# A change to a kernel

A Trainium2 kernel in raw Bass. Each change is traced through the code before it is run; then its result is given, and at the end why.

## The inputs

From the reference program:

~~~python
kernel_name = 'mk_conv_attn_hybrid_d2_conv_nhwc512_r4_eaf68a'
~~~

The reference program's inputs, by name, type and shape:

~~~text
x: float32 [16, 16, 16, 128]
L0_conv_w_qkv: float32 [1536, 128]
L0_conv_pos_embedding: float32 [15, 15]
L0_conv_w_out: float32 [128, 512]
L0_conv_b_out: float32 [128]
L1_attn_w_qkv: float32 [128, 384]
L1_attn_b_qkv: float32 [384]
L1_attn_w_out: float32 [128, 128]
L1_attn_b_out: float32 [128]
L1_ffn_router_w: float32 [8, 128]
L1_ffn_router_b: float32 [8]
L1_ffn_fc1_w: float32 [8, 512, 128]
L1_ffn_fc1_b: float32 [8, 512]
L1_ffn_fc2_w: float32 [8, 128, 256]
L1_ffn_fc2_b: float32 [8, 128]
~~~

## The kernel

This version passes the check below. Parts that the changes do not touch are left out, as marked.

~~~python
import numpy as np
import concourse.bass as bass
from concourse import mybir
from contextlib import ExitStack
B, C = 16, 128
TOK = 256
NTOK = B * TOK
H0, D0 = 16, 32
NCH = H0 * D0 // 128
WIN = 64
NWIN = TOK // WIN
H1, D1 = 8, 16
# ... lines 13 to 15 left out
E, HID, TOPK = 8, 256, 2
NFC = E * HID // 128
GRP = 512
NGRP = NTOK // GRP
PBUFS = 4
AU, BU = 4, 8
GU = 10
SCALE0 = D0 ** -0.5
SCALE1 = C ** -0.5
EPS = 1e-5
LOOP_FROM, LOOP_TO = 4, 14
# ... lines 27 to 32 stand in the diff
    def cols(self, width):
        return bass.ds(self.j * width, width)
def wait(eng, sem, value):
    if isinstance(value, int) and value <= 0:
        return
    eng.wait_ge(sem, value)
# ... lines 39 to 62 left out
def hybrid_kernel(nc, x_tok, x_ch, w0, wo0, bo0, pos, mask, ident_d, gmat_d, sel_d, iota_d,
# ... lines 64 to 67 left out
    with ctx:
        def sb(name, shape, dt=f32):
            return ctx.enter_context(nc.sbuf_tensor(name, shape, dt))
# ... lines 71 to 74 left out
        ident = sb("ident", [128, 128])
# ... lines 76 to 88 left out
        rws = sb("rws", [C, E])
        rbs = sb("rbs", [128, 2, E])
        xch = sb("xch", [C, NTOK])
        res2 = xch
        tnx = sb("tnx", [C, NTOK])
        logit = sb("logit", [128, 2 * B, E])
# ... lines 95 to 100 stand in the diff
            kbd0 = [sf(f"kbd0_{p}", [128, NCH, 4, TOK]) for p in range(2)]
            q0 = sf("q0", [128, 2, NCH, TOK])
            v0 = sf("v0", [128, 2, NWIN, H0 // 2, 2, D0])
        f1s = sb("f1s", [C, 2 * NFC * 128])
        f1h = sb("f1h", [C, 2 * NFC * 128], f32r)
        f2s = sb("f2s", [128, NFC, C])
        f1l = sb("f1l", [C, 2 * NFC * 128], f32r)
# ... lines 108 to 110 left out
        def sa_(name, shape, dt=f32):
            return attention.enter_context(nc.sbuf_tensor(name, shape, dt))
# ... lines 113 to 118 left out
        gst = sa_("gst", [C, B, 6])
        gmv = sa_("gmv", [C, B, 2])
# ... lines 121 to 126 stand in the diff
        kst0 = sa_("kst0", [128, NCH, TOK])
        o0 = sa_("o0", [128, NCH, TOK])
        w0s = o0[:, :, :].rearrange("p a b -> p (a b)")
        xt = sa_("xt", [128, 2, 2, C])
# ... lines 131 to 148 stand in the diff
        rca = sa_("rca", [128, 2, 8])
# ... lines 150 to 156 left out
        sel = sb("sel", [128, E, 128], f32r)
        f2bst = sb("f2bst", [128, C], f32r)
        mx8 = sb("mx8", [128, 2 * B, 8])
        ix8 = sb("ix8", [128, 2 * B, 8], u32)
        ixf = sb("ixf", [128, 2 * B, 8])
        rdel = sb("rdel", [128, 2 * B, 1])
        rexp = sb("rexp", [128, 2 * B, 1])
        rden = sb("rden", [128, 2 * B, 1])
        wt1 = sb("wt1", [128, 2 * B, 1])
        wt2 = sb("wt2", [128, 2 * B, 1])
        cwa = sb("cwa", [128, 2 * B, E])
        cwb = sb("cwb", [128, 2 * B, E])
        cws = sb("cws", [128, 2 * B, E])
        cwt = sb("cwt", [128, NTOK], f32r)
        tgh, tgl = [sb("tgh0", [C, GRP], f32r)], [sb("tgl0", [C, GRP], f32r)]
        sels = sb("sels", [128, E, 128])
# ... lines 173 to 185 left out
        pG, pM, pSA, pSB, pTA, pTB, pOA, pOB = (bank(n) for n in ("pG", "pM", "pSA", "pSB", "pTA", "pTB", "pOA", "pOB"))
# ... lines 187 to 192 left out
        d_f1, d_f2, d_f = sem("d_f1"), sem("d_f2"), sem("d_f")
        d_sel = sem("d_sel")
# ... lines 195 to 200 left out
        g_mm, g_ev = sem("g_mm"), sem("g_ev")
        k0_dma = [sem("k0_dma0"), sem("k0_dma1")]
        sa_mm, sa_add, sa_max, sa_sub, sa_exp, sa_sum, sa_rcp, sa_nrm = (
            sem(n) for n in ("sa_mm", "sa_add", "sa_max", "sa_sub", "sa_exp", "sa_sum", "sa_rcp", "sa_nrm"))
        ta_mm, ta_ev, oa_mm, oa_ev = (sem(n) for n in ("ta_mm", "ta_ev", "oa_mm", "oa_ev"))
        sb_mm, sb_max, sb_exp, sb_rcp, sb_nrm = (sem(n) for n in ("sb_mm", "sb_max", "sb_exp", "sb_rcp", "sb_nrm"))
        tb_mm, tb_ev, ob_mm, ob_ev = (sem(n) for n in ("tb_mm", "tb_ev", "ob_mm", "ob_ev"))
# ... lines 208 to 212 left out
        m_v, m_vev, m_tb, m_ctr, r_ctr = (sem(n) for n in ("m_v", "m_vev", "m_tb", "m_ctr", "r_ctr"))
        r_o, r_t, r_st, r_ag, r_eps, r_pow, r_tn, r_T, r_f, r_x, r_lg, r_lgev = (
            sem(n) for n in ("r_o", "r_t", "r_st", "r_ag", "r_eps", "r_pow", "r_tn", "r_T", "r_f", "r_x",
                             "r_lg", "r_lgev"))
        c_f1h, c_f1l, c_tgh, c_tgl, c_sel, c_b2z, c_b2h, c_b2l, c_cwz, c_f2h, c_f2l = (
            sem(n) for n in ("c_f1h", "c_f1l", "c_tgh", "c_tgl", "c_sel", "c_b2z", "c_b2h", "c_b2l", "c_cwz", "c_f2h", "c_f2l"))
        q_max, q_ix, q_ixf, q_d, q_exp, q_den, q_w1, q_w2, q_a, q_b, q_am, q_bm, q_cw = (
            sem(n) for n in ("q_max", "q_ix", "q_ixf", "q_d", "q_exp", "q_den", "q_w1", "q_w2", "q_a", "q_b",
                             "q_am", "q_bm", "q_cw"))
        ct_mm, ct_hi, ct_lo = sem("ct_mm"), sem("ct_hi"), sem("ct_lo")
        e_cw, e_h1, e_h2, e_sil, e_gat, e_act, e_ahi, e_alo, e_y = (
            sem(n) for n in ("e_cw", "e_h1", "e_h2", "e_sil", "e_gat", "e_act", "e_ahi", "e_alo", "e_y"))
        y_ev, y_T, y_add = sem("y_ev"), sem("y_T"), sem("y_add")
# ... lines 226 to 231 left out
        def peeled(i):
            return [Image(i + lag, (i + lag) // 2, (i + lag) % 2) if 0 <= i + lag < B else None for lag in LAGS]
        def looped(it, p):
            first = LOOP_FROM + p
            return [Image(it * 2 + (first + lag), it + (first + lag) // 2, (first + lag) % 2) for lag in LAGS]
        def pipeline(eng, iteration, after=None):
            for i in range(-2, LOOP_FROM):
                iteration(*peeled(i))
                if after is not None:
                    after(i)
# ... lines 242 to 251 stand in the diff
            with eng.Fori(0, (NGRP - 4) // 2) as it:
                for p in range(2):
                    group(it * 2 + (3 + p), it + (3 + p) // 2, (3 + p) % 2, True)
            group(NGRP - 1, (NGRP - 1) // 2, (NGRP - 1) % 2, True)
            group(NGRP, NGRP // 2, NGRP % 2, False)
        def pieces(c):
            e, hc = c // 2, c % 2
# ... lines 259 to 264 stand in the diff
            return J.j * GU + use - (1 if isinstance(J.j, int) and J.j < 2 else 0)
# ... lines 266 to 268 left out
        def _(sp):
# ... lines 270 to 289 left out
            sp.dma_start(rws[:, :], rw).then_inc(d_c1, 16)
            sp.dma_start(rbs[:, :, :], rb.partition_broadcast(128)).then_inc(d_c1, 16)
            sp.dma_start(f1bs[:, :], f1b).then_inc(d_f, 16)
            sp.dma_start(f2bs[0:E, :], f2b).then_inc(d_f, 16)
# ... lines 294 to 300 stand in the diff
                    wait(sp, g_ev, G.j * GU + (chunk_use(NCH - 1) + 1))
                    if isinstance(G.j, int) and G.j < 2:
                        sp.wait_ge(z_kv[G.j], 1)
                    for h in range(4):
                        sp.dma_start(kbd0[G.par][32 * h:32 * h + 32, :, h, :],
                                     kst0[32 * h:32 * h + 32, :, :]).then_inc(k0_dma[G.par], 16)
                if A is not None:
                    sp.dma_start(xt[:, A.par, :, :],
                                 xt_v[:, bass.ds(A.j, 1), :, :].rearrange("p b s c -> p (b s) c"))\
                      .then_inc(xt_dma[A.par], 16)
                if M is not None:
                    wait(sp, m_klo, M.j + 1)
                    if isinstance(M.j, int) and M.j < 2:
                        sp.wait_ge(z_k1, M.j + 1)
                    for h in range(8):
                        rows = slice(D1 * h, D1 * h + D1)
                        sp.dma_start(kbd1[M.par][rows, :, :, h % 4, :].bitcast(f32), kst1[rows, :, :, :].bitcast(f32))\
                          .then_inc(k1_dma[M.par], 16)
            def after(i):
                if i == B - 1:
                    sp.wait_ge(sa_mm, (B - 1) * AU)
                    sp.dma_start(f1s[:, :], f1).then_inc(d_f1, 16)
                if i == B:
                    sp.wait_ge(sa_mm, B * AU)
                    sp.dma_start(f2s[:, :, :], f2.rearrange("p (j d) -> p j d", d=C)).then_inc(d_f2, 16)
                    sp.wait_ge(m_v, B)
                    sp.dma_start(sels[:, :, :], sel_d.rearrange("p (e c) -> p e c", e=E)).then_inc(d_sel, 16)
# ... lines 328 to 335 left out
        def _(pool):
            pool.memset(half[:, :], -0.5).then_inc(z_half, 1)
            pool.wait_ge(z_half, 1)
            def group_roots(part):
                t = slice(GN_PARTS[part].start, GN_PARTS[part].stop)
                pool.wait_ge(gn_eps, part + 1)
# ... lines 342 to 348 stand in the diff
                    pool.memset(kbd0[0][:, :, :, :], 0.0)
# ... lines 350 to 356 stand in the diff
                        pool.wait_ge(xt_dma[M.par], M.half * 16 + 16)
                        pool.tensor_tensor(xt[:, M.par, :, :], xt[:, M.par, :, :], bo0s[:, :, :],
                                           ALU.add).then_inc(m_xb, 1)
# ... lines 360 to 398 left out
                    if X is not None and n == 0:
# ... lines 400 to 403 left out
                        pool.wait_ge(x_c, X.j + 1)
                        pool.tensor_tensor(xns[:, :], xns[:, :], grs[:, X.cols(1)].to_broadcast([C, TOK]),
                                           ALU.mult).then_inc(x_s, 1)
                    if X is not None and n == 4:
# ... lines 408 to 422 stand in the diff
                        wait(pool, e_y, g * 16 + (c - 5))
                        pool.tensor_tensor(actl[:, k % 4, :], act[:, k % 4, :], acth[:, k % 4, :].bitcast(f32),
                                           ALU.subtract).then_inc(e_alo, 1)
            ffn(pool, group)
        @block.scalar
        def _(a):
# ... lines 429 to 431 left out
            a.wait_ge(d_w0, 16)
# ... lines 433 to 439 stand in the diff
                        if n == 0:
                            wait(a, k0_dma[(G.par + 1) % 2],
                                 (G.half + G.par) * 64 if not isinstance(G.j, int) or G.j > 0 else 0)
                        a.activation(kst0[:, n, :], projection(G, chunk_use(n))[:, 0:TOK], ACT.Copy).then_inc(g_ev, 1)
                    else:
                        wait(a, sa_mm, (G.j - 1) * AU)
                        if isinstance(G.j, int) and G.j < 2:
# ... lines 447 to 453 stand in the diff
                        a.activation(v1[:, Bm.par, :, :], pM[:, :].rearrange("p (a b) -> p a b", a=2),
                                     ACT.Copy).then_inc(m_vev, 1)
                    for J, pr in values_made(G, A, n):
                        a.wait_ge(g_mm, J.j * GU + (value_use(pr) + 1))
# ... lines 458 to 460 left out
                        for w in range(2):
                            for half_ in range(2):
                                last = a.activation(
# ... lines 464 to 509 left out
                    if A is not None and n % 2 == 1:
                        u = n // 2
                        a.wait_ge(sa_sub, A.j * AU + (u + 1))
                        a.activation(pa[:, u % 2, :, :], pa[:, u % 2, :, :], ACT.Exp).then_inc(sa_exp, 1)
# ... lines 514 to 521 stand in the diff
                        wait(a, sb_rcp, Bm.j * BU + (n + 1 - PBUFS))
                        wait(a, tb_mm, Bm.j * BU + (n + 1 - PBUFS))
                        for qc in range(2):
                            last = a.activation(pb[:, b, qc, :], (pSB, pSA)[n % 2][:, qc * TOK:(qc + 1) * TOK], ACT.Exp,
# ... lines 526 to 529 left out
                    for J, k in steps_back(Bm, R, n, 2):
                        wait(a, tb_mm, J.j * BU + (k + 1))
                        wait(a, ob_mm, J.j * BU + (k - 1))
                        a.activation(ptb[:, k % 2, :, :], pTB[:, :].rearrange("p (a b) -> p a b", a=2),
                                     ACT.Copy).then_inc(tb_ev, 1)
                    if G is not None and n % 2 == 0:
                        keys_or_queries(n)
                    for J, u in turned(A, M, n):
# ... lines 538 to 551 stand in the diff
                    a.activation(w1s[:, 0:QK1], w1s[:, 0:QK1], ACT.Copy, scale=SCALE1).then_inc(c_w1s, 1)
# ... lines 553 to 582 stand in the diff
                for c in range(16 if main else 5):
# ... lines 584 to 589 left out
                    if (main and c >= 2) or (c < 2 and not first):
# ... lines 591 to 593 left out
                        a.activation(acth[:, k % 4, :], act[:, k % 4, :], ACT.Copy).then_inc(e_ahi, 1)
# ... lines 595 to 602 stand in the diff
                        a.activation(yt[:, :], (pOA, pOB)[1 - par][:, :], ACT.Copy).then_inc(y_ev, 1)
                    if c == 8 and main and not (isinstance(g, int) and g == NGRP - 1):
                        wait(a, e_h2, g * 16)
                        a.activation(tgh[1 - par][:, :], tnx[:, bass.ds(g * GRP + GRP, GRP)],
# ... lines 607 to 609 left out
        def _(v):
# ... lines 611 to 644 left out
            for pr in range(2):
                for ky in range(8):
                    last = v.tensor_tensor(bias0[:, pr, :, ky], posr[:, :, 7 - ky], masks[:, pr, :, ky], ALU.add)
            last.then_inc(c_bias, 1)
# ... lines 649 to 665 stand in the diff
                        for g in range(2):
                            last = v.scalar_tensor_tensor(kst1[:, 1, g, :], pM[:, g * TOK:(g + 1) * TOK],
                                                          bk1s[:, g:g + 1], kst1[:, 0, g, :].bitcast(f32),
                                                          ALU.add, ALU.subtract)
                        last.then_inc(m_klo, 1)
                    if M is not None and n == 7:
                        v.wait_ge(m_qhi, M.j + 1)
                        for g in range(2):
                            last = v.scalar_tensor_tensor(q1[64:, M.par, g, :], pM[64:, g * TOK:(g + 1) * TOK],
                                                          bq1x[64:, g:g + 1], q1[64:, M.par, g, :].bitcast(f32),
                                                          ALU.add, ALU.subtract)
                        last.then_inc(m_qlo, 1)
# ... lines 678 to 684 stand in the diff
                        v.wait_ge(m_xb, M.j + 1)
                        wait(v, m_tb, M.j)
                        v.tensor_tensor(t1[:, :, :], pM[:, 0:TOK].rearrange("p (s c) -> p s c", s=2),
                                        xt[:, M.par, :, :], ALU.add).then_inc(m_t, 1)
                        v.wait_ge(m_t, M.j + 1)
                        for s in range(2):
                            last = v.bn_stats(st1[:, s, :], t1[:, s, :])
# ... lines 692 to 740 left out
                    if R is not None and n == 5:
                        v.wait_ge(r_t, R.j + 1)
                        for s in range(2):
                            last = v.bn_stats(st2[:, s, :], t2[:, s, :])
                        last.then_inc(r_st, 1)
                        v.wait_ge(r_st, R.j + 1)
                        v.tensor_scalar(res2[:, R.cols(TOK)], t2[:, :, :].rearrange("p s c -> p (s c)"),
                                        1.0, None, ALU.mult)
                        for s in range(2):
                            last = v.bn_aggr(mv2[:, s, :], st2[:, s, :])
# ... lines 751 to 820 stand in the diff
                    if main:
# ... lines 822 to 826 left out
                    if (main and c > 0) or (c == 0 and not first):
# ... lines 828 to 831 left out
                        v.tensor_tensor(act[:, k % 4, :], gat[:, k % 4, :], (pG, pM)[(k // 2) % 2][:, :],
                                        ALU.mult).then_inc(e_act, 1)
                    if first and c in (1, 3):
                        h = slice((c // 2) * NFC // 2, (c // 2 + 1) * NFC // 2)
# ... lines 836 to 843 stand in the diff
                            v.wait_ge(y_dma[1 - par], (gh - 1 + par) * 16)
                        v.tensor_tensor(yo[:, 1 - par, :], (pOA, pOB)[1 - par][:, :],
                                        res2[:, bass.ds(g * GRP - GRP, GRP)], ALU.add).then_inc(y_add, 1)
                    if c == 9 and main and not (isinstance(g, int) and g == NGRP - 1):
# ... lines 848 to 852 left out
        def _(pe):
# ... lines 854 to 857 left out
            def group_means(part):
                images = GN_PARTS[part]
                pe.wait_ge(gn_e2, part + 1)
                pe.matmul(pOB[:, 2 * images.start:2 * images.stop], gmat[:, :],
                          gmv[:, images.start:images.stop, :].rearrange("p b t -> p (b t)"),
# ... lines 863 to 869 stand in the diff
                        if isinstance(G.j, int) and G.j == 0:
                            pe.wait_ge(c_w0l, 1)
                        if isinstance(G.j, int) and G.j == 1:
                            pe.wait_ge(gn_cp, 1)
                            group_means(1)
                    wait(pe, g_ev, projection_read(G, chunk_use(n)))
# ... lines 876 to 882 stand in the diff
                            pe.wait_ge(k1_dma[Bm.par], Bm.half * 128 + 128)
                        wait(pe, sb_exp, Bm.j * BU + (n - 1))
                        if A is not None and n % 2 == 1:
                            pe.wait_ge(sa_add, A.j * AU + (n // 2 + 1))
                        for qc in range(2):
                            for part in range(2):
                                mm = pe.matmul((pSB, pSA)[n % 2][:, qc * TOK:(qc + 1) * TOK],
# ... lines 890 to 960 left out
                    if M is not None and n == 2:
# ... lines 962 to 966 left out
                        for s in range(2):
                            for c in range(NCH):
                                mm = pe.matmul(pM[:, s * C:(s + 1) * C], o0[:, c, s * 128:(s + 1) * 128],
                                               wo0s[:, c, :], start=(c == 0), stop=(c == NCH - 1))
                        mm.then_inc(m_o, 1)
                    if R is not None and n == 4:
                        pe.wait_ge(ob_ev, R.j + 1)
                        if A is not None:
                            pe.wait_ge(oa_ev, A.j * AU + 1)
                        else:
                            pe.wait_ge(oa_ev, B * AU)
# ... lines 978 to 984 stand in the diff
                        pe.wait_ge(m_tn, M.j + 1)
                        for s in range(2):
                            mm = pe.transpose(pM[:, s * 128:(s + 1) * 128], tn1[:, s, :], ident[:, :])
# ... lines 988 to 1000 left out
                    if M is not None and n == 7:
                        pe.wait_ge(m_qlo, M.j + 1)
                        for s in range(2):
                            mm = split_product(pM[:, s * TOK:(s + 1) * TOK], t1h[:, s * 128:(s + 1) * 128],
                                               t1l[:, s * 128:(s + 1) * 128], w1h[:, 2 * QK1:], w1l[:, 2 * QK1:])
                        mm.then_inc(m_v, 1)
                    if R is not None and n == 6:
                        pe.wait_ge(r_tn, R.j + 1)
# ... lines 1009 to 1015 stand in the diff
                        if Bm is not None:
# ... lines 1017 to 1024 stand in the diff
                        pr = n // NCH
                        if isinstance(G.j, int) and G.j == 0:
                            pe.wait_ge(c_wvl, 1)
# ... lines 1028 to 1052 stand in the diff
                    if main:
                        if c % 2 == 0:
# ... lines 1055 to 1070 left out
                    if (main and c >= 4) or (c < 4 and not first):
                        k = (c - 4) % 16
                        y = (pOA, pOB)[par if c >= 4 else 1 - par]
                        pe.wait_ge(e_alo, g * 16 + (c - 3))
                        if first and k in (0, 8):
# ... lines 1076 to 1094 stand in the diff
                            mm = pe.transpose((pOA, pOB)[1 - par][:, s * 128:(s + 1) * 128],
                                              yt[:, s * 128:(s + 1) * 128], ident[:, :])
                        mm.then_inc(y_T, 1)
# ... lines 1098 to 1116 left out
    sel = np.zeros((128, E, 128), np.float32)
    for e in range(E):
        sel[[e, 32 + e], e, :] = 1.0
    iota = np.tile(np.arange(E, dtype=np.float32), (128, 1))
# ... lines 1121 to 1162 left out
~~~

## The check

Each version is built for the chip and then run in the instruction-level simulator with its race detector on. The run must end, and the outputs must be finite and agree with the reference within bounds. A version can fail by a data race, a semaphore race, a deadlock, NaN or inf, wrong values, a read of memory that it has not written, or a refusal by the build. The simulator fills memory that was never written with NaN and refuses most reads of bytes that still belong to an earlier tile.

## Change 1, to the kernel above

~~~diff
--- before.py
+++ after.py
@@ -27,6 +27,7 @@
 C0_DMAS, C1_DMAS, F_DMAS = 3 * 16, 8 * 16, 5 * 16
 GN_FIRST = B // 4
 EARLY = 12
+LAST_STEPS = 3
 class Image:
     def __init__(self, j, half, par):
         self.j, self.half, self.par = j, half, par
@@ -95,6 +96,11 @@
         f1bs = sb("f1bs", [128, 2 * NFC])
         f2bs = sb("f2bs", [128, C])
         iota = sb("iota", [128, E])
+        o1 = sb("o1", [128, 2, TOK])
+        t1b = sb("t1b", [128, 2, 2, C])
+        t2 = sb("t2", [128, 2, C])
+        st2, mv2, rs2, tn2 = sb("st2", [128, 2, 6]), sb("mv2", [128, 2, 2]), sb("rs2", [128, 2]), sb("tn2", [128, 2, C])
+        t2f = sb("t2f", [C, TOK])
         with ExitStack() as first:
             def sf(name, shape):
                 return first.enter_context(nc.sbuf_tensor(name, shape, f32))
@@ -121,6 +127,7 @@
         gsum = sa_("gsum", [C, B, 2])
         gsq = sa_("gsq", [C, B])
         grs = sa_("grs", [C, B])
+        st1, mv1, rs1, tn1 = sa_("st1", [128, 2, 6]), sa_("mv1", [128, 2, 2]), sa_("rs1", [128, 2]), sa_("tn1", [128, 2, C])
         xns = sa_("xns", [C, TOK])
         xnh = sa_("xnh", [C, 2, TOK], f32r)
         xnl = sa_("xnl", [C, 2, TOK], f32r)
@@ -131,18 +138,10 @@
         t1 = sa_("t1", [128, 2, C])
         t1h = sa_("t1h", [C, TOK], f32r)
         t1l = sa_("t1l", [C, TOK], f32r)
-        t1b = sa_("t1b", [128, 2, 2, C])
-        t2 = sa_("t2", [128, 2, C])
-        st1, st2 = sa_("st1", [128, 2, 6]), sa_("st2", [128, 2, 6])
-        mv1, mv2 = sa_("mv1", [128, 2, 2]), sa_("mv2", [128, 2, 2])
-        tn1, tn2 = sa_("tn1", [128, 2, C]), sa_("tn2", [128, 2, C])
-        rs1, rs2 = sa_("rs1", [128, 2]), sa_("rs2", [128, 2])
-        t2f = sa_("t2f", [C, TOK])
         q1 = sa_("q1", [128, 2, 2, TOK], f32r)
         kst1 = sa_("kst1", [128, 2, 2, TOK], f32r)
         kbd1 = [sa_(f"kbd1_{p}", [128, 2, 2, 4, TOK], f32r) for p in range(2)]
         v1 = sa_("v1", [128, 2, 2, H1 * PAD1])
-        o1 = sa_("o1", [128, 2, TOK])
         pa = sa_("pa", [128, 2, 8, WIN])
         mxa = sa_("mxa", [128, 2, 8])
         sma = sa_("sma", [128, 2, 8])
@@ -242,10 +241,20 @@
             with eng.Fori(0, (LOOP_TO - LOOP_FROM) // 2) as it:
                 for p in range(2):
                     iteration(*looped(it, p))
-            for i in range(LOOP_TO, B + 4):
+            for i in range(LOOP_TO, B + 2):
                 iteration(*peeled(i))
                 if after is not None:
                     after(i)
+            iteration(*peeled(B + 2), steps=range(LAST_STEPS))
+        def beside(iteration, c):
+            if c < 8 - LAST_STEPS:
+                iteration(*peeled(B + 2), steps=range(LAST_STEPS + c, LAST_STEPS + c + 1))
+            elif c < 10 - LAST_STEPS:
+                iteration(*peeled(B + 3), steps=(range(0, 2), range(2, 3))[c - (8 - LAST_STEPS)])
+        def draining(A, M, Bm):
+            if A is None and M is not None and M.j == B - 1:
+                return 0
+            return 1 if M is None and Bm is not None else None
         def ffn(eng, group):
             for g in range(3):
                 group(g, g // 2, g % 2, True)
@@ -259,6 +268,10 @@
             return (e * 4 + hc, e * 4 + 2 + hc)
         def tiles(part):
             return slice(0, 2 * EARLY) if part == 0 else slice(2 * EARLY, 2 * B)
+        def last_bank(M, Bm):
+            return pOB if M is None and Bm is None else pOA
+        def logit_bank(R):
+            return pOB if R is None else pM
         def projection(J, use):
             return pM if isinstance(J.j, int) and J.j < 2 and use % 2 else pG
         def projection_read(J, use):
@@ -294,7 +307,7 @@
             sp.dma_start(f2bs[32:32 + E, :], f2b).then_inc(d_f, 16)
             sp.dma_start(f2bs[64:64 + E, :], f2b).then_inc(d_f, 16)
             sp.dma_start(iota[:, :], iota_d).then_inc(d_f, 16)
-            def iteration(X, G, A, M, Bm, R, L):
+            def iteration(X, G, A, M, Bm, R, L, steps=range(8)):
                 if A is not None:
                     wait(sp, m_t, A.j - 1)
                 if G is not None:
@@ -342,7 +355,7 @@
                 pool.tensor_tensor(grs[:, t], gsq[:, t], half[:, t], ALU.pow).then_inc(gn_pow, 1)
                 pool.wait_ge(gn_pow, part + 1)
             group_roots(0)
-            def iteration(X, G, A, M, Bm, R, L):
+            def iteration(X, G, A, M, Bm, R, L, steps=range(8)):
                 if X is not None and isinstance(X.j, int) and X.j == GN_FIRST:
                     group_roots(1)
                 if X is not None and isinstance(X.j, int) and X.j == 1:
@@ -350,7 +363,7 @@
                     pool.memset(v0[:, 0, :, :, :, :], 0.0).then_inc(z_kv[0], 1)
                 if X is not None and isinstance(X.j, int) and X.j in (2, 3):
                     pool.memset(kbd1[X.par][:, :, :, :, :].bitcast(f32), 0.0).then_inc(z_k1, 1)
-                for n in range(8):
+                for n in steps:
                     if n == 0 and M is not None:
                         if isinstance(M.j, int) and M.j == 0:
                             pool.wait_ge(d_c0, C0_DMAS)
@@ -408,15 +421,17 @@
                         pool.wait_ge(x_h, X.j + 1)
                         pool.tensor_tensor(xnl[:, X.par, :], xns[:, :], xnh[:, X.par, :].bitcast(f32),
                                            ALU.subtract).then_inc(x_l, 1)
-            def after(i):
-                if i == B:
-                    pool.wait_ge(m_v, B)
-                    pool.memset(cwt[:, :].bitcast(f32), 0.0).then_inc(c_cwz, 1)
-            pipeline(pool, iteration, after)
-            pool.wait_ge(r_lgev, B)
+                    if draining(A, M, Bm) == 1 and n < 4:
+                        pool.wait_ge(m_v, B)
+                        w = slice(n * NTOK // 4, (n + 1) * NTOK // 4)
+                        pool.memset(cwt[:, w].bitcast(f32), 0.0).then_inc(c_cwz, 1)
+            pipeline(pool, iteration)
+            pool.wait_ge(ob_mm, B * BU)
             def group(g, gh, par, main):
                 first = isinstance(g, int) and g == 0
                 for c in range(16 if main else 2):
+                    if first:
+                        beside(iteration, c)
                     if c >= 2 or not first:
                         k = (c - 2) % 16
                         pool.wait_ge(e_ahi, g * 16 + (c - 1))
@@ -433,7 +448,15 @@
             a.activation(w0h[:, :], w0s, ACT.Copy).then_inc(c_w0h, 1)
             a.wait_ge(d_wv, 16)
             a.activation(wvh[:, :], wvs, ACT.Copy).then_inc(c_wvh, 1)
-            def iteration(X, G, A, M, Bm, R, L):
+            def choice_exponentials(part):
+                a.wait_ge(q_d, part + 1)
+                t = tiles(part)
+                a.activation(rexp[:, t, :], rdel[:, t, :], ACT.Exp).then_inc(q_exp, 1)
+            def weights_high(g, bank):
+                a.wait_ge(ct_mm, g + 1)
+                a.activation(cwt[0:E, g * GRP:(g + 1) * GRP], bank[0:E, :], ACT.Copy)
+                a.activation(cwt[64:64 + E, g * GRP:(g + 1) * GRP], bank[0:E, :], ACT.Copy).then_inc(ct_hi, 1)
+            def iteration(X, G, A, M, Bm, R, L, steps=range(8)):
                 def keys_or_queries(n):
                     a.wait_ge(g_mm, G.j * GU + (chunk_use(n) + 1))
                     if n < NCH:
@@ -447,7 +470,7 @@
                             a.wait_ge((c_wvl, c_w1l)[G.j], 1)
                         a.activation(q0[:, G.par, n - NCH, :], projection(G, chunk_use(n))[:, 0:TOK], ACT.Copy,
                                      scale=SCALE0).then_inc(g_ev, 1)
-                for n in range(8):
+                for n in steps:
                     if Bm is not None and n == 0:
                         a.wait_ge(m_v, Bm.j + 1)
                         wait(a, ob_mm, (Bm.j - 1) * BU)
@@ -514,8 +537,8 @@
                     if R is not None and n == 7:
                         a.wait_ge(r_T, R.j + 1)
                         wait(a, r_lg, R.j)
-                        a.activation(t2f[:, :], pOA[:, 0:TOK], ACT.Copy).then_inc(r_f, 1)
-                        a.activation(tnx[:, R.cols(TOK)], pOA[:, 0:TOK], ACT.Copy).then_inc(r_x, 1)
+                        a.activation(t2f[:, :], last_bank(M, Bm)[:, 0:TOK], ACT.Copy).then_inc(r_f, 1)
+                        a.activation(tnx[:, R.cols(TOK)], last_bank(M, Bm)[:, 0:TOK], ACT.Copy).then_inc(r_x, 1)
                     if Bm is not None:
                         b = n % PBUFS
                         wait(a, sb_max, Bm.j * BU + (n + 1))
@@ -538,14 +561,30 @@
                         wait(a, ta_mm, J.j * AU + (u + 1))
                         wait(a, oa_mm, J.j * AU + (u - 1))
                         a.activation(pta[:, u % 2, :], pTA[:, :], ACT.Copy).then_inc(ta_ev, 1)
-            def choice_exponentials(part):
-                a.wait_ge(q_d, part + 1)
-                t = tiles(part)
-                a.activation(rexp[:, t, :], rdel[:, t, :], ACT.Exp).then_inc(q_exp, 1)
-            def weights_high(g, bank):
-                a.wait_ge(ct_mm, g + 1)
-                a.activation(cwt[0:E, g * GRP:(g + 1) * GRP], bank[0:E, :], ACT.Copy)
-                a.activation(cwt[64:64 + E, g * GRP:(g + 1) * GRP], bank[0:E, :], ACT.Copy).then_inc(ct_hi, 1)
+                    if draining(A, M, Bm) == 0 and n % 2 == 0:
+                        a.wait_ge(sa_mm, B * AU)
+                        a.wait_ge(d_f1, 16)
+                        w = slice(n // 2 * NFC * 64, (n // 2 + 1) * NFC * 64)
+                        a.activation(f1h[:, w], f1s[:, w], ACT.Copy).then_inc(c_f1h, 1)
+                    if draining(A, M, Bm) == 0 and n == 5:
+                        choice_exponentials(0)
+                    if draining(A, M, Bm) == 1 and n == 1:
+                        a.wait_ge(m_v, B)
+                        a.wait_ge(r_x, 2)
+                        a.activation(tgh[0][:, :], tnx[:, 0:GRP], ACT.Copy).then_inc(c_tgh, 1)
+                    if draining(A, M, Bm) == 1 and n == 3:
+                        a.wait_ge(c_b2z, 1)
+                        a.wait_ge(d_f, F_DMAS)
+                        for r in range(3):
+                            last = a.activation(f2bst[32 * r:32 * r + E, :], f2bs[32 * r:32 * r + E, :], ACT.Copy)
+                        last.then_inc(c_b2h, 1)
+                    if draining(A, M, Bm) == 1 and n == 5:
+                        a.wait_ge(d_sel, 16)
+                        a.activation(sel[:, :, :], sels[:, :, :], ACT.Copy).then_inc(c_sel, 1)
+                    if draining(A, M, Bm) == 1 and n == 6:
+                        a.wait_ge(c_cwz, 4)
+                        for g in range(2):
+                            weights_high(g, (pG, pTA)[g])
             def after(i):
                 if i == -1:
                     a.wait_ge(d_c1, C1_DMAS)
@@ -553,30 +592,8 @@
                     a.wait_ge(c_w1s, 1)
                     a.activation(w1h[:, :], w1s, ACT.Copy).then_inc(c_w1h, 1)
                     a.activation(bq1x[:, :], bq1s[:, :], ACT.Copy, scale=SCALE1).then_inc(c_bq, 1)
-                if i == B:
-                    a.wait_ge(m_v, B)
-                    a.wait_ge(d_f1, 16)
-                    for q in range(4):
-                        w = 2 * NFC * 128 // 4
-                        a.activation(f1h[:, q * w:(q + 1) * w], f1s[:, q * w:(q + 1) * w], ACT.Copy).then_inc(c_f1h, 1)
-                    a.wait_ge(r_x, 2)
-                    a.activation(tgh[0][:, :], tnx[:, 0:GRP], ACT.Copy).then_inc(c_tgh, 1)
-                    a.wait_ge(c_b2z, 1)
-                    a.wait_ge(d_f, F_DMAS)
-                    for r in range(3):
-                        last = a.activation(f2bst[32 * r:32 * r + E, :], f2bs[32 * r:32 * r + E, :], ACT.Copy)
-                    last.then_inc(c_b2h, 1)
-                if i == B + 1:
-                    choice_exponentials(0)
-                    a.wait_ge(d_sel, 16)
-                    a.activation(sel[:, :, :], sels[:, :, :], ACT.Copy).then_inc(c_sel, 1)
-                if i == B + 2:
-                    a.wait_ge(c_cwz, 1)
-                    for g in range(EARLY // 2):
-                        weights_high(g, (pG, pTA)[g % 2])
             pipeline(a, iteration, after)
-            a.wait_ge(r_lgev, B)
-            choice_exponentials(1)
+            a.wait_ge(ob_mm, B * BU)
             a.wait_ge(d_f2, 16)
             def group(g, gh, par, main):
                 first = isinstance(g, int) and g == 0
@@ -595,8 +612,12 @@
                     if first and c < 2:
                         h = slice(c * NFC // 2, (c + 1) * NFC // 2)
                         a.activation(f2h[:, h, :], f2s[:, h, :], ACT.Copy).then_inc(c_f2h, 1)
-                    if first and c in (9, 13):
-                        weights_high(EARLY // 2 + (c - 9) // 4, pOB)
+                    if first:
+                        beside(iteration, c)
+                    if first and c == 8:
+                        choice_exponentials(1)
+                    if isinstance(g, int) and g < 3 and c in (9, 12):
+                        weights_high(2 + 2 * g + (c - 9) // 3, (pOA, pOB)[1 - par])
                     if c == 4 and not first:
                         a.wait_ge(e_y, g * 16)
                         wait(a, y_T, g - 1)
@@ -649,17 +670,57 @@
             statistics(GN_PARTS[1], 2)
             v.memset(kbd0[1][:, :, :, :], 0.0)
             v.memset(v0[:, 1, :, :, :, :], 0.0).then_inc(z_kv[1], 1)
-            def iteration(X, G, A, M, Bm, R, L):
+            def best_two(part):
+                t, n = tiles(part), part + 1
+                for k in range(t.start, t.stop):
+                    last = v.max(mx8[:, k, :], logit[:, k, :])
+                last.then_inc(q_max, 1)
+                v.wait_ge(q_max, n)
+                v.tensor_tensor(rdel[:, t, :], mx8[:, t, 1:2], mx8[:, t, 0:1], ALU.subtract).then_inc(q_d, 1)
+            def best_experts(part):
+                t, n = tiles(part), part + 1
+                for k in range(t.start, t.stop):
+                    last = v.max_index(ix8[:, k, :], mx8[:, k, :], logit[:, k, :])
+                last.then_inc(q_ix, 1)
+                v.wait_ge(q_ix, n)
+                v.tensor_copy(ixf[:, t, :], ix8[:, t, :]).then_inc(q_ixf, 1)
+            def expert_weights(part):
+                t, n = tiles(part), part + 1
+                full = [128, t.stop - t.start, E]
+                v.wait_ge(q_exp, n)
+                v.tensor_scalar(rden[:, t, :], rexp[:, t, :], 1.0, None, ALU.add).then_inc(q_den, 1)
+                v.wait_ge(q_ixf, n)
+                v.tensor_tensor(cwa[:, t, :], iota[:, :].unsqueeze(1).to_broadcast(full),
+                                ixf[:, t, 0:1].to_broadcast(full), ALU.is_equal).then_inc(q_a, 1)
+                v.wait_ge(q_den, n)
+                v.reciprocal(wt1[:, t, :], rden[:, t, :]).then_inc(q_w1, 1)
+                v.tensor_tensor(cwb[:, t, :], iota[:, :].unsqueeze(1).to_broadcast(full),
+                                ixf[:, t, 1:2].to_broadcast(full), ALU.is_equal).then_inc(q_b, 1)
+                v.wait_ge(q_w1, n)
+                v.tensor_tensor(wt2[:, t, :], rexp[:, t, :], wt1[:, t, :], ALU.mult).then_inc(q_w2, 1)
+                v.wait_ge(q_a, n)
+                v.tensor_tensor(cwa[:, t, :], cwa[:, t, :], wt1[:, t, :].to_broadcast(full), ALU.mult).then_inc(q_am, 1)
+                v.wait_ge(q_b, n)
+                v.wait_ge(q_w2, n)
+                v.tensor_tensor(cwb[:, t, :], cwb[:, t, :], wt2[:, t, :].to_broadcast(full), ALU.mult).then_inc(q_bm, 1)
+                v.wait_ge(q_am, n)
+                v.wait_ge(q_bm, n)
+                v.tensor_tensor(cws[:, t, :], cwa[:, t, :], cwb[:, t, :], ALU.add).then_inc(q_cw, 1)
+            def weights_low(g, bank):
+                v.wait_ge(ct_hi, g + 1)
+                v.tensor_tensor(cwt[32:32 + E, g * GRP:(g + 1) * GRP], bank[0:E, :],
+                                cwt[0:E, g * GRP:(g + 1) * GRP].bitcast(f32), ALU.subtract).then_inc(ct_lo, 1)
+            def iteration(X, G, A, M, Bm, R, L, steps=range(8)):
                 def reciprocal_b(n):
                     b = n % PBUFS
                     v.wait_ge(sb_exp, Bm.j * BU + (n + 1))
                     wait(v, sb_nrm, Bm.j * BU + (n + 1 - PBUFS))
                     v.reciprocal(rcb[:, b, :], smb[:, b, :]).then_inc(sb_rcp, 1)
-                for n in range(8):
+                for n in steps:
                     if L is not None and n == 2:
                         v.wait_ge(r_lg, L.j + 1)
                         v.tensor_tensor(logit[:, bass.ds(L.j * 2, 2), :],
-                                        pM[:, 0:2 * E].rearrange("p (s e) -> p s e", s=2), rbs[:, :, :],
+                                        logit_bank(R)[:, 0:2 * E].rearrange("p (s e) -> p s e", s=2), rbs[:, :, :],
                                         ALU.add).then_inc(r_lgev, 1)
                     if M is not None and n == 6:
                         v.wait_ge(m_khi, M.j + 1)
@@ -678,7 +739,7 @@
                     if R is not None and n == 5:
                         v.wait_ge(r_o, R.j + 1)
                         v.wait_ge(m_tb, R.j + 1)
-                        v.tensor_tensor(t2[:, :, :], pOA[:, 0:TOK].rearrange("p (s c) -> p s c", s=2),
+                        v.tensor_tensor(t2[:, :, :], last_bank(M, Bm)[:, 0:TOK].rearrange("p (s c) -> p s c", s=2),
                                         t1b[:, R.par, :, :], ALU.add).then_inc(r_t, 1)
                     if M is not None and n == 3:
                         v.wait_ge(m_o, M.j + 1)
@@ -751,70 +812,42 @@
                         last.then_inc(r_ag, 1)
                         v.wait_ge(r_ag, R.j + 1)
                         v.tensor_scalar(rs2[:, :], mv2[:, :, 1], EPS, None, ALU.add).then_inc(r_eps, 1)
-            def choose(part):
-                t, n = tiles(part), part + 1
-                full = [128, t.stop - t.start, E]
-                for k in range(t.start, t.stop):
-                    last = v.max(mx8[:, k, :], logit[:, k, :])
-                last.then_inc(q_max, 1)
-                v.wait_ge(q_max, n)
-                v.tensor_tensor(rdel[:, t, :], mx8[:, t, 1:2], mx8[:, t, 0:1], ALU.subtract).then_inc(q_d, 1)
-                for k in range(t.start, t.stop):
-                    last = v.max_index(ix8[:, k, :], mx8[:, k, :], logit[:, k, :])
-                last.then_inc(q_ix, 1)
-                v.wait_ge(q_ix, n)
-                v.tensor_copy(ixf[:, t, :], ix8[:, t, :]).then_inc(q_ixf, 1)
-                v.wait_ge(q_exp, n)
-                v.tensor_scalar(rden[:, t, :], rexp[:, t, :], 1.0, None, ALU.add).then_inc(q_den, 1)
-                v.wait_ge(q_ixf, n)
-                v.tensor_tensor(cwa[:, t, :], iota[:, :].unsqueeze(1).to_broadcast(full),
-                                ixf[:, t, 0:1].to_broadcast(full), ALU.is_equal).then_inc(q_a, 1)
-                v.wait_ge(q_den, n)
-                v.reciprocal(wt1[:, t, :], rden[:, t, :]).then_inc(q_w1, 1)
-                v.tensor_tensor(cwb[:, t, :], iota[:, :].unsqueeze(1).to_broadcast(full),
-                                ixf[:, t, 1:2].to_broadcast(full), ALU.is_equal).then_inc(q_b, 1)
-                v.wait_ge(q_w1, n)
-                v.tensor_tensor(wt2[:, t, :], rexp[:, t, :], wt1[:, t, :], ALU.mult).then_inc(q_w2, 1)
-                v.wait_ge(q_a, n)
-                v.tensor_tensor(cwa[:, t, :], cwa[:, t, :], wt1[:, t, :].to_broadcast(full), ALU.mult).then_inc(q_am, 1)
-                v.wait_ge(q_b, n)
-                v.wait_ge(q_w2, n)
-                v.tensor_tensor(cwb[:, t, :], cwb[:, t, :], wt2[:, t, :].to_broadcast(full), ALU.mult).then_inc(q_bm, 1)
-                v.wait_ge(q_am, n)
-                v.wait_ge(q_bm, n)
-                v.tensor_tensor(cws[:, t, :], cwa[:, t, :], cwb[:, t, :], ALU.add).then_inc(q_cw, 1)
-            def weights_low(g, bank):
-                v.wait_ge(ct_hi, g + 1)
-                v.tensor_tensor(cwt[32:32 + E, g * GRP:(g + 1) * GRP], bank[0:E, :],
-                                cwt[0:E, g * GRP:(g + 1) * GRP].bitcast(f32), ALU.subtract).then_inc(ct_lo, 1)
+                    if draining(A, M, Bm) == 0 and n == 2:
+                        v.wait_ge(g_mm, B * GU)
+                        v.wait_ge(r_lgev, EARLY)
+                        best_two(0)
+                    if draining(A, M, Bm) == 0 and n == 4:
+                        best_experts(0)
+                    if draining(A, M, Bm) == 0 and n == 6:
+                        v.wait_ge(d_f, F_DMAS)
+                        expert_weights(0)
+                    if (draining(A, M, Bm) == 0 and n in (3, 5, 7)) or (draining(A, M, Bm) == 1 and n == 0):
+                        v.wait_ge(oa_mm, B * AU)
+                        q = (n - 3) // 2 if n else 3
+                        v.wait_ge(c_f1h, q + 1)
+                        w = slice(q * NFC * 64, (q + 1) * NFC * 64)
+                        v.tensor_tensor(f1l[:, w], f1s[:, w], f1h[:, w].bitcast(f32), ALU.subtract).then_inc(c_f1l, 1)
+                    if draining(A, M, Bm) == 1 and n == 1:
+                        v.wait_ge(m_v, B)
+                        v.memset(f2bst[:, :].bitcast(f32), 0.0).then_inc(c_b2z, 1)
+                    if draining(A, M, Bm) == 1 and n == 2:
+                        v.wait_ge(c_tgh, 1)
+                        v.tensor_tensor(tgl[0][:, :], tnx[:, 0:GRP], tgh[0][:, :].bitcast(f32),
+                                        ALU.subtract).then_inc(c_tgl, 1)
+                    if draining(A, M, Bm) == 1 and n == 4:
+                        v.wait_ge(c_b2h, 1)
+                        v.tensor_tensor(f2bst[64:64 + E, :], f2bs[64:64 + E, :], f2bst[64:64 + E, :].bitcast(f32),
+                                        ALU.subtract).then_inc(c_b2l, 1)
+                    if draining(A, M, Bm) == 1 and n == 7:
+                        for g in range(2):
+                            weights_low(g, (pG, pTA)[g])
             def after(i):
                 if i == -1:
                     v.wait_ge(c_w1h, 1)
                     v.tensor_tensor(w1l[:, :], w1s, w1h[:, :].bitcast(f32), ALU.subtract).then_inc(c_w1l, 1)
                     group_variance(GN_PARTS[1], 2)
-                if i == B:
-                    v.wait_ge(m_v, B)
-                    v.memset(f2bst[:, :].bitcast(f32), 0.0).then_inc(c_b2z, 1)
-                    w = 2 * NFC * 128 // 4
-                    for q in range(4):
-                        v.wait_ge(c_f1h, q + 1)
-                        v.tensor_tensor(f1l[:, q * w:(q + 1) * w], f1s[:, q * w:(q + 1) * w],
-                                        f1h[:, q * w:(q + 1) * w].bitcast(f32), ALU.subtract).then_inc(c_f1l, 1)
-                    v.wait_ge(c_tgh, 1)
-                    v.tensor_tensor(tgl[0][:, :], tnx[:, 0:GRP], tgh[0][:, :].bitcast(f32),
-                                    ALU.subtract).then_inc(c_tgl, 1)
-                    v.wait_ge(c_b2h, 1)
-                    v.tensor_tensor(f2bst[64:64 + E, :], f2bs[64:64 + E, :], f2bst[64:64 + E, :].bitcast(f32),
-                                    ALU.subtract).then_inc(c_b2l, 1)
-                if i == B + 1:
-                    v.wait_ge(r_lgev, EARLY)
-                    choose(0)
-                if i == B + 2:
-                    for g in range(EARLY // 2):
-                        weights_low(g, (pG, pTA)[g % 2])
             pipeline(v, iteration, after)
-            v.wait_ge(r_lgev, B)
-            choose(1)
+            v.wait_ge(ob_mm, B * BU)
             def group(g, gh, par, main):
                 first = isinstance(g, int) and g == 0
                 for c in range(16 if main else 7):
@@ -836,8 +869,13 @@
                         v.wait_ge(c_f2h, c // 2 + 1)
                         v.tensor_tensor(f2l[:, h, :], f2s[:, h, :], f2h[:, h, :].bitcast(f32),
                                         ALU.subtract).then_inc(c_f2l, 1)
-                    if first and c in (10, 14):
-                        weights_low(EARLY // 2 + (c - 10) // 4, pOB)
+                    if first:
+                        beside(iteration, c)
+                    if first and c in (7, 8, 9):
+                        v.wait_ge(r_lgev, B)
+                        (best_two, best_experts, expert_weights)[c - 7](1)
+                    if isinstance(g, int) and g < 3 and c in (10, 13):
+                        weights_low(2 + 2 * g + (c - 10) // 3, (pOA, pOB)[1 - par])
                     if c == 6 and not first:
                         v.wait_ge(y_T, g)
                         if not (isinstance(g, int) and g < 3):
@@ -863,7 +901,11 @@
                           start=True, stop=True).then_inc(gn_mm, 1)
             pe.wait_ge(d_gm, 16)
             group_means(0)
-            def iteration(X, G, A, M, Bm, R, L):
+            def turn_weights(g, bank):
+                for s in range(GRP // 128):
+                    mm = pe.transpose(bank[0:E, s * 128:(s + 1) * 128], cws[:, g * 4 + s, :], ident[:, :])
+                mm.then_inc(ct_mm, 1)
+            def iteration(X, G, A, M, Bm, R, L, steps=range(8)):
                 def keys_or_queries(n):
                     if n == 0:
                         pe.wait_ge(x_l, G.j + 1)
@@ -876,7 +918,7 @@
                     c = NCH + n if n < NCH else n - NCH
                     split_product(projection(G, chunk_use(n))[:, 0:TOK], w0h[:, c * 128:(c + 1) * 128], w0l[:, c * 128:(c + 1) * 128],
                                   xnh[:, G.par, :], xnl[:, G.par, :]).then_inc(g_mm, 1)
-                for n in range(8):
+                for n in steps:
                     if Bm is not None:
                         if n == 0:
                             pe.wait_ge(m_qlo, Bm.j + 1)
@@ -978,7 +1020,7 @@
                             pe.wait_ge(r_x, R.j)
                         for s in range(2):
                             for g in range(2):
-                                mm = pe.matmul(pOA[:, s * C:(s + 1) * C], o1[:, g, s * 128:(s + 1) * 128],
+                                mm = pe.matmul(last_bank(M, Bm)[:, s * C:(s + 1) * C], o1[:, g, s * 128:(s + 1) * 128],
                                                wo1s[:, g, :], start=(g == 0), stop=(g == 1))
                         mm.then_inc(r_o, 1)
                     if M is not None and n == 4:
@@ -1009,7 +1051,7 @@
                         if A is not None:
                             pe.wait_ge(oa_ev, A.j * AU + 2)
                         for s in range(2):
-                            mm = pe.transpose(pOA[:, s * 128:(s + 1) * 128], tn2[:, s, :], ident[:, :])
+                            mm = pe.transpose(last_bank(M, Bm)[:, s * 128:(s + 1) * 128], tn2[:, s, :], ident[:, :])
                         mm.then_inc(r_T, 1)
                     if L is not None and n == 1:
                         pe.wait_ge(r_f, L.j + 1)
@@ -1017,8 +1059,9 @@
                             pe.wait_ge(m_vev, Bm.j + 1)
                         else:
                             wait(pe, r_lgev, L.j)
+                            wait(pe, r_x, L.j + 1)
                         for s in range(2):
-                            mm = pe.matmul(pM[:, s * E:(s + 1) * E], t2f[:, s * 128:(s + 1) * 128], rws[:, :],
+                            mm = pe.matmul(logit_bank(R)[:, s * E:(s + 1) * E], t2f[:, s * 128:(s + 1) * 128], rws[:, :],
                                            start=True, stop=True)
                         mm.then_inc(r_lg, 1)
                     if G is not None and n % NCH == NCH - 1:
@@ -1028,25 +1071,19 @@
                         pe.wait_ge(g_ev, projection_read(G, value_use(pr)))
                         split_product(projection(G, value_use(pr))[:, :], xnh[:, G.par, pr * 128:(pr + 1) * 128],
                                       xnl[:, G.par, pr * 128:(pr + 1) * 128], wvh[:, :], wvl[:, :]).then_inc(g_mm, 1)
-            def turn_weights(g, bank):
-                for s in range(GRP // 128):
-                    mm = pe.transpose(bank[0:E, s * 128:(s + 1) * 128], cws[:, g * 4 + s, :], ident[:, :])
-                mm.then_inc(ct_mm, 1)
-            def after(i):
-                if i == B + 2:
-                    pe.wait_ge(q_cw, 1)
-                    pe.wait_ge(g_ev, B * GU)
-                    pe.wait_ge(ta_ev, B * AU)
-                    for g in range(EARLY // 2):
-                        if g >= 2:
-                            pe.wait_ge(ct_lo, g - 1)
-                        turn_weights(g, (pG, pTA)[g % 2])
-            pipeline(pe, iteration, after)
-            pe.wait_ge(r_lgev, B)
+                    if draining(A, M, Bm) == 1 and n == 5:
+                        pe.wait_ge(q_cw, 1)
+                        pe.wait_ge(g_ev, B * GU)
+                        pe.wait_ge(ta_ev, B * AU)
+                        for g in range(2):
+                            turn_weights(g, (pG, pTA)[g])
+            pipeline(pe, iteration)
+            pe.wait_ge(r_lgev, B - 1)
+            pe.wait_ge(r_x, B - 1)
             pe.wait_ge(c_tgl, 1)
             pe.wait_ge(c_b2l, 1)
             pe.wait_ge(c_sel, 1)
-            pe.wait_ge(ct_lo, EARLY // 2)
+            pe.wait_ge(ct_lo, 2)
             def group(g, gh, par, main):
                 first = isinstance(g, int) and g == 0
                 for c in range(16 if main else 6):
@@ -1076,19 +1113,22 @@
                             pe.wait_ge(c_f2l, k // 8 + 1)
                         if k == 0:
                             wait(pe, y_add, g - 1)
-                            if isinstance(g, int) and g == 1:
-                                pe.wait_ge(ct_lo, NGRP)
+                            pe.wait_ge(ct_lo, 2 + 2 * g if isinstance(g, int) and g < 3 else NGRP)
                             pe.matmul(y[:, :], f2bst[:, :], cwt[:, bass.ds(g * GRP, GRP)], start=True, stop=False)
                         pe.matmul(y[:, :], f2h[:, k, :], acth[:, k % 4, :], start=False, stop=False)
                         pe.matmul(y[:, :], f2l[:, k, :], acth[:, k % 4, :], start=False, stop=False)
                         pe.matmul(y[:, :], f2h[:, k, :], actl[:, k % 4, :], start=False, stop=(k == 15))\
                             .then_inc(e_y, 1)
-                    if first and c in (8, 12):
-                        if c == 8:
+                    if first:
+                        beside(iteration, c)
+                    if isinstance(g, int) and g < 3 and c in (8, 11):
+                        if g:
+                            pe.wait_ge(y_add, g)
+                        if g == 2:
                             pe.wait_ge(q_cw, 2)
-                        else:
-                            pe.wait_ge(ct_lo, EARLY // 2 + 1)
-                        turn_weights(EARLY // 2 + (c - 8) // 4, pOB)
+                        if c == 11:
+                            pe.wait_ge(ct_lo, 3 + 2 * g)
+                        turn_weights(2 + 2 * g + (c - 8) // 3, (pOA, pOB)[1 - par])
                     if c == 5 and not first:
                         pe.wait_ge(y_ev, g)
                         for s in range(GRP // 128):
~~~

### Trace

1. The diff, hunk by hunk.
- `LAST_STEPS = 3`.
- `o1`, `t1b`, `t2`, `st2`, `mv2`, `rs2`, `tn2`, `t2f` move from the `attention` stack to the base. `st1`, `mv1`, `rs1`, `tn1` move up inside it.
- `pipeline` ends after steps 0..2 of iteration B+2. `beside` plays the remaining steps inside FFN group 0. `draining` returns 0, 1 or None.
- `last_bank` selects pOB or pOA; `logit_bank` selects pOB or pM.
- SP: only the signature of `iteration`.
- Pool: `cwt` memset in four parts (`c_cwz`), then a wait on `ob_mm`.
- ACT: `f1h`, `rexp`, `tgh`, `f2bst`, `sel` and `cwt` writes move into steps. Turned weights 2..7 are spread over groups 0..2.
- DVE: `choose` is split in three; `f1l`, `tgl`, `f2bst` and the low weights move.
- PE: turns 0 and 1 go to pG/pTA in step 5 of B+1. Turns 2..7 go to `(pOA, pOB)[1 - par]`. The `r_lgev` wait before the groups drops from B to B-1, and `r_x` B-1 is added.

2. Lags. X is i+2, G i+1, A i, M i-1, Bm i-2, R i-3, L i-4, as the range -2..B+3 and the tests imply (`LAGS` itself is left out). `draining` is 0 at i=16 (M.j=15) and 1 at i=17 (Bm.j=15). At i=18, R.j=15 and L.j=14. At i=19 only L.j=15 remains. In the Fori, A is never None and M is never None, so both tests are false.

3. Does `beside` cover every step? c=0..4 give B+2 steps 3..7; c=5 gives B+3 steps 0 and 1; c=6 gives step 2. L needs n=1 (PE) and n=2 (DVE), so nothing printed is lost.

4. Are the weights staged early over live bytes? `f1s` is 2·16·128·4 = 16 KiB, the size of `kbd0_0`. `f1h` falls on `kbd0_1`, `f2s` (8 KiB) on `q0`, `f1l` (16 KiB) on `v0`. The last readers are counted by `sa_mm` 64 for `kbd0` and `q0`, and by `oa_mm` 64 for `v0`. ACT has `a.wait_ge(sa_mm, B * AU)` and DVE has `v.wait_ge(oa_mm, B * AU)`. Both close.

5. `best_two(0)` writes `mx8` at i=16 while M=15 is live. From `sel`, the choice buffers through `cws` end at about 11.1 KiB of the former attention region. What lies there is in omitted lines 113-118. The wait `g_mm, B * GU` covers the last reads of the w0/wv weights, and nothing printed contradicts that cover. `cwt`, `f2bst` and `tgh` wait for `m_v` 16, `sels` likewise in SP. The late R and L steps use the moved buffers, now in the base, so FFN buffers cannot cover them. The three elementwise engines wait for `ob_mm` 128 before group 0, which is after the last `ptb`/`v1` reads. The space total cannot be formed; the move adds about 7 KiB to the FFN phase.

6. Circular waits at i=16? ACT produces `c_f1h` 1..4 at n=0,2,4,6; DVE consumes them at n=3,5,7 and then n=0 of i=17. `q_d` 1 at DVE n=2 feeds ACT n=5, whose `q_exp` 1 feeds DVE n=6. At i=17: `c_tgh` n=1 to n=2; `c_b2z` n=1 to n=3; `c_b2h` n=3 to n=4; `q_cw` to PE n=5; `c_cwz` 4 after Pool n=3, used at ACT n=6; `ct_hi` 2 to DVE n=7. No cycle appears.

7. Weights in group order. The pre-wait `ct_lo, 2` covers slices 0 and 1. Group 0 makes 2 and 3, group 1 makes 4 and 5, group 2 makes 6 and 7 after `q_cw` 2. The k=0 waits are 2, 4, 6 and then 8. Slice 2 is read from group 2 onward, after `ct_lo` 4 was met in group 1. `q_cw` 2 is made by DVE at c=9 of group 0 with `q_exp` 2 from ACT c=8, fed by `q_d` 2 from DVE c=7. This closes.

8. pOB in group 0. The second half of B+2 uses pOB: PE c=1 writes `r_o` after `ob_ev`, DVE reads at c=2, PE transposes at c=3 after `r_tn`, ACT reads at c=4. At c=5 PE waits `r_f` 16, `r_lgev` 15 and `wait(pe, r_x, L.j + 1)` = 16, then writes `logit_bank(R)` = pOB columns 0..15. DVE reads them at its c=6: `logit_bank(R)[:, 0:2 * E]` with `.then_inc(r_lgev, 1)`, making 16.

9. Who next writes pOB? At c=8 of group 0, par=0, PE runs `turn_weights(2, (pOA, pOB)[1 - par])`, a transpose into `bank[0:E, ...]` over all 512 columns. This overlaps rows 0..7, columns 0..15 of the logits. The waits there are `if g:` y_add (skipped for g=0), `if g == 2` (skipped) and `if c == 11` (skipped). Is `r_lgev` 16 waited on by PE elsewhere? The pre-wait is now `pe.wait_ge(r_lgev, B - 1)` = 15, and step L waits for 15. No printed PE wait reaches 16.

10. Does another wait order it? PE at c=8 waits `e_alo` 5. That comes from Pool c=6 (k=4), from `e_ahi` 5, from `e_act` 5 at DVE c=5. DVE c=5 precedes the logit read of c=6. `c_f2l` 1 comes from DVE c=1, and value 2 is waited for only at k=8, PE c=12.
The waits for the c=8 gate-weight broadcast and hidden-layer matmuls are in omitted lines 1055-1070. With pG reused from pieces 4 and 5, the buffer needs `e_act` 6, incremented at the top of DVE c=6. With hidden banks in two pairs, it needs `e_gat` 7, probably also near that top. Both increments stand before `beside(iteration, c)` in the DVE body, so neither would include the logit read. Only a hidden wait stricter than the reuse requires would order it.

11. Consequence. PE may overwrite pOB while DVE's add still reads it. The Trainium skill's PSUM page also makes simultaneous TensorE write and VectorE read of one bank and quadrant a collision. The old code had `pe.wait_ge(r_lgev, B)` before any such turn.

12. Other bank handoffs. pM is first rewritten at c=2 after `r_lgev` 15, which covers image 14's logits. pOA at c=4 follows `r_x` 15 and is not used by image 15. pG and pTA are released by `ct_lo` 2. Turns in groups 1 and 2 wait for `y_add` 1 and 2, which frees pOA and pOB. All close.

13. Weighing. The one printed access without an order is the c=8 transpose into pOB against DVE's read of the last logits. Values would usually be right since DVE tends to be done, and in any case a race report would come before wrong values. The doubt lies in the omitted PE waits. The forecast is a data race.

Verdict before the run: it fails with a data race (chance of passing: 42 in 100).

### Result

The version failed with a data race.

~~~text
PsumBankConflict: PSUM bank conflict (core 0): PE WRITE(pOB) and the earlier DVE READ(pOB) both use PSUM bank 7, partitions 0-31, and nothing orders them: the earlier instruction is DVE instruction #1027 and engine PE is only synchronized with DVE instructions through #1026.
Prior Instruction I-4691 : DVE TensorTensor wait:S[r_lg]>=16 out=[dt.float32@logit_set+240:[[256, 128], [1, 16]]] in=[dt.float32@pOB_set:[[512, 128], [1, 16]], dt.float32@rbs_set:[[16, 128], [1, 16]]] op=AluOpType.add  update:S[r_lgev]++1
Current Instruction I-8238 :  PE Matmult out=[dt.float32@pOB_set:[[512, 8], [1, 128]]] in=[dt.float32@ident_set:[[128, 128], [1, 128]], dt.float32@cws_set+64:[[256, 128], [1, 8]]] start_tensor_calc=True stop_tensor_calc=True is_transpose=True tile_size=(128, 32) tile_position=(0, 0) 
~~~

## Trying a fix

Steps 9 to 11 found this. DVE #1027, I-4691, is the last logit add that raises `r_lgev`; I-8238 is the first transpose of `turn_weights(2, pOB)`, with PE synchronized only through #1026. The turn in group 0 has to wait for `r_lgev` at `B`.

~~~diff
--- before.py
+++ after.py
@@ -1125,4 +1125,6 @@
                         if g:
                             pe.wait_ge(y_add, g)
+                        else:
+                            pe.wait_ge(r_lgev, B)
                         if g == 2:
                             pe.wait_ge(q_cw, 2)
~~~

The wait at c=8 of group 0 holds PE until the add that makes `r_lgev` 16 has completed, so `pOB` is free. No cycle: DVE makes that count at c=6 from `r_lg` 16, which PE raised at c=5. Later turns keep `y_add` and `ct_lo`. The patch adds no memory. The remaining risk is a second fault, hidden until now in later groups or in left-out lines; the printed handoffs there close, so a pass is likely. Chance of passing: 83 in 100.

The patched version passed the check.

The run confirms the patched version passes, though it was not run on a chip. The wait cures the fault: PE's first turn into pOB now follows the completed read, and the second turn of group 0 follows it in queue order. PE's queue is held there until the last logit add is done; the rest of the change stays. No other printed place shows the same slip.

## Why change 1 failed

The deciding rule is the checker's bank rule: it reports a TensorE write and a VectorE read in one bank and quadrant when nothing orders them; by the Trainium skill's PSUM page the two at the same time collide, and the read can return wrong data. Before the change, `pe.wait_ge(r_lgev, B)` stood ahead of the groups and so ahead of any turn into that bank. A chip would be exposed to harm if the two overlap in time; that is not run.

The trace in hindsight. Step 9 decided the case, and the result settles step 10's doubt about the omitted PE waits: none of them ordered the read before the turn.

The lags that step 2 inferred fit the printed code. The last readers that step 4 names for `kbd0`, `q0` and `v0`, step 5 on what omitted lines 113-118 hold, and step 10's guess at `e_gat` rested on unprinted lines. The trace named no second fault, and the patched version's pass shows none.

To carry over. When a change postpones the last read of a PSUM bank and lowers the consumer count that PE waited for, find the next PE write to that bank and check that some wait of PE, on the final count or on a count that another engine raises after that read, orders the write behind it, in the first group as well as the later ones.
